# A change to a kernel

A Trainium2 kernel in Tile. Each change is traced through the code before it is run; then its result is given, and at the end why.

## The inputs

From the reference program:

~~~python
kernel_name = 'mk_adj_resnorm_d2_adj_256_6290b1'
~~~

## The kernel

This version passes the check below.

~~~python
import math
from contextlib import ExitStack
import concourse.bass as bass
import concourse.tile as tile
from concourse import mybir
from concourse.masks import make_identity
from concourse._compat import with_exitstack
F32 = mybir.dt.float32
BF16 = mybir.dt.bfloat16
I32 = mybir.dt.int32
U16 = mybir.dt.uint16
AF = mybir.ActivationFunctionType
ALU = mybir.AluOpType
AX = mybir.AxisListType
PSUM = bass.MemoryType.PSUM
EPS = 1e-5
HEADS = 8
FAR = 2.0**120
LIMIT = 1e20
@with_exitstack
def kernel_body(ctx: ExitStack, tc: tile.TileContext, t: dict, out: bass.AP):
    nc = tc.nc
    x, adj = t["x"], t["adj"]
    B, N, D = x.shape
    P = 128
    NQ = N // P
    ND = D // P
    HD = D // HEADS
    HPC = P // HD
    DFF = t["L0_gnn_W1"].shape[1]
    NF = DFF // P
    SCALE = 1.0 / math.sqrt(HD)
    const = ctx.enter_context(tc.tile_pool(name="const", bufs=1))
    ctx.enter_context(nc.allow_non_contiguous_dma(reason="biases, once"))
    ident = const.tile([P, P], F32, name="ident")
    make_identity(nc, ident)
    ident_b = const.tile([P, P], BF16, name="ident_b")
    nc.vector.tensor_copy(ident_b, ident)
    neg_half = const.tile([P, NQ], F32, name="neg_half")
    nc.gpsimd.memset(neg_half, -0.5)
    ones = const.tile([P, HD], F32, name="ones")
    nc.gpsimd.memset(ones, 1.0)
    total = const.tile([P, N // HD], F32, name="total")
    nc.gpsimd.memset(total, 0.0)
    resident = []
    def weight(name):
        w = t[name]
        k, m = w.shape
        w_t = const.tile([P, k // P, m], F32, name=f"w_{name}")
        resident.append((w_t, w.rearrange("(c p) m -> p c m", p=P)))
        return w_t
    def spread(name, start=0, size=D):
        v = t[name]
        v_t = const.tile([P, size], F32, name=f"s_{name}")
        src = bass.AP(tensor=v.tensor, offset=v.offset + start, ap=[[0, P], [1, size]])
        resident.append((v_t, src))
        return v_t
    def column(name, start=0, size=D):
        v_t = const.tile([P, size // P], F32, name=f"c_{name}_{start}")
        resident.append((v_t, t[name][start : start + size].rearrange("(c p) -> p c", p=P)))
        return v_t
    wqkv = weight("L0_gnn_Wqkv")
    proj = [
        (
            [wqkv[:, :, i * D : (i + 1) * D] for i in range(3)],
            column("L0_gnn_bqkv", 0),
            column("L0_gnn_bqkv", D),
            column("L0_gnn_bqkv", 2 * D),
        )
    ]
    wo = [weight("L0_gnn_Wo")]
    bo = [spread("L0_gnn_bo")]
    w1, b1 = weight("L0_gnn_W1"), column("L0_gnn_b1", 0, DFF)
    w2, b2 = weight("L0_gnn_W2"), spread("L0_gnn_b2")
    g1, be1 = spread("L0_gnn_ln1_g"), spread("L0_gnn_ln1_b")
    g2, be2 = spread("L0_gnn_ln2_g"), spread("L0_gnn_ln2_b")
    proj.append(
        (
            [weight(f"L1_gnn_W{c}") for c in "qkv"],
            column("L1_gnn_bq"),
            column("L1_gnn_bk"),
            column("L1_gnn_bv"),
        )
    )
    wo.append(weight("L1_gnn_Wo"))
    bo.append(spread("L1_gnn_bo"))
    bov = [const.tile([P, D], F32, name=f"bov_{layer}") for layer in range(2)]
    def statistics(small, y, n):
        c = y.shape[1]
        mv = small.tile([P, c, 2], F32, tag="mv", name=f"mv_{n}")
        rs = small.tile([P, c], F32, tag="rs", name=f"rs_{n}")
        for i in range(c):
            st = small.tile([P, 6], F32, tag="st", name=f"st_{n}_{i}")
            nc.vector.bn_stats(st, y[:, i, :])
            nc.vector.bn_aggr(mv[:, i, :], st)
        nc.gpsimd.tensor_scalar(rs, mv[:, :, 1], EPS, None, ALU.add)
        nc.gpsimd.tensor_tensor(rs, rs, neg_half[:, :c], ALU.pow)
        return mv, rs
    def norm(small, dst, y, n):
        mv, rs = statistics(small, y, n)
        for i in range(y.shape[1]):
            nc.vector.tensor_scalar(
                dst[:, i, :], y[:, i, :], mv[:, i, 0:1], rs[:, i : i + 1], ALU.subtract, ALU.mult
            )
    def norm_affine(small, dst, y, g, b, n):
        mv, rs = statistics(small, y, n)
        for i in range(y.shape[1]):
            c = small.tile([P, D], F32, tag="cent", name=f"cent_{n}_{i}", bufs=2)
            nc.vector.scalar_tensor_tensor(c, y[:, i, :], mv[:, i, 0:1], g, ALU.subtract, ALU.mult)
            nc.vector.scalar_tensor_tensor(dst[:, i, :], c, rs[:, i : i + 1], b, ALU.mult, ALU.add)
    def plain(pools: ExitStack):
        work = pools.enter_context(tc.tile_pool(name="work", bufs=2))
        small = pools.enter_context(tc.tile_pool(name="small", bufs=4))
        ps_s = pools.enter_context(tc.tile_pool(name="ps_s", bufs=1, space=PSUM))
        ps_a = pools.enter_context(tc.tile_pool(name="ps_a", bufs=1, space=PSUM))
        ps_d = pools.enter_context(tc.tile_pool(name="ps_d", bufs=3, space=PSUM))
        hbm = pools.enter_context(tc.tile_pool(name="hbm", bufs=2, space=bass.MemoryType.DRAM))
        BEATS = ND * NQ
        def value_bias(layer):
            ps = ps_d.tile([P, D], F32, tag="d", name=f"psB_{layer}")
            bv = proj[layer][3]
            for k in range(ND):
                nc.tensor.matmul(
                    ps, bv[:, k : k + 1].to_broadcast([P, P]), wo[layer][:, k, :], start=(k == 0), stop=(k == ND - 1)
                )
            nc.vector.tensor_tensor(bov[layer], ps, bo[layer], ALU.add)
        def add_row(dst, row):
            nc.gpsimd.dma_start(out=dst, in_=row[:, None, :].to_broadcast([P, NQ, D]), accum_op=ALU.add)
        class Absent:
            def __getattr__(self, name):
                return lambda *args, **kw: None
        class Graph:
            def __init__(self, b):
                self.b = b
                self.mv, self.rs, self.pf, self.total = {}, {}, {}, {}
            def tile(self, tag, shape, dtype=F32, **kw):
                t = work.tile([P, *shape], dtype, tag=tag, name=f"{tag}_{self.b}", **kw)
                setattr(self, tag, t)
                return t
            def load(self):
                if not hasattr(self, "x"):
                    nc.sync.dma_start(out=self.tile("x", [NQ, D]), in_=x[self.b].rearrange("(c p) d -> p c d", p=P))
            def again(self):
                if not hasattr(self, "x1"):
                    nc.sync.dma_start(out=self.tile("x1", [NQ, D]), in_=x[self.b].rearrange("(c p) d -> p c d", p=P))
            def cast(self):
                if hasattr(self, "code"):
                    return
                self.code = hbm.tile([N, N], BF16, tag="code", name=f"code_{self.b}")
                nc.gpsimd.dma_start(
                    out=self.code.rearrange("(p c) k -> p (c k)", p=P),
                    in_=adj[self.b].rearrange("(p c) k -> p (c k)", p=P),
                )
            def entries(self):
                if hasattr(self, "m0"):
                    return
                nc.sync.dma_start(
                    out=self.tile("m0", [NQ, N], BF16), in_=self.code.rearrange("(c p) k -> p c k", p=P)
                )
                self.tile("m1", [NQ, N], BF16, bufs=3)
                for i in range(NQ):
                    nc.sync.dma_start_transpose(out=self.m1[:, i, :], in_=self.code[:, i * P : (i + 1) * P])
            def masks(self):
                nc.vector.tensor_tensor(self.m0, self.m0, self.m1, ALU.max)
                diagonal = self.m0.rearrange("p c (k q) -> p (c k) q", q=P)[:, :: NQ + 1, :]
                nc.vector.tensor_tensor(diagonal, diagonal, ident_b[:, None, :].to_broadcast([P, NQ, P]), ALU.max)
                nc.vector.tensor_scalar(self.m0, self.m0, 0.0, None, ALU.is_gt)
                nc.vector.tensor_scalar(self.m1, self.m1, 0.0, None, ALU.not_equal)
            def constants(self, a, b):
                for dst, src in resident[a:b]:
                    nc.sync.dma_start(out=dst, in_=src)
            def once(self):
                if self.b == 0:
                    value_bias(0)
            def once1(self):
                if self.b == 0:
                    value_bias(1)
            def residual(self):
                add_row(self.x1, bov[0])
                add_row(self.x, be2)
            def flip(self, n, i):
                if i == 0:
                    self.tile("v", [NQ, D])
                    self.tile("kT", [ND, N])
                if n > 0:
                    h, j = divmod(i, 2)
                    dst, src = self.flipped(n, h)[:, :, j * P : (j + 1) * P], getattr(self, f"x{n}")[:, i, :]
                    nc.sync.dma_start_transpose(out=dst, in_=src.bitcast(U16))
                elif self.b > 0:
                    src = x[self.b, i * 2 * P : (i + 1) * 2 * P, :]
                    nc.sync.dma_start_transpose(out=self.flipped(0, i), in_=src.bitcast(U16))
            def flipped(self, n, h):
                t = self.x2[:, :2, :] if n == 1 else self.v[:, 2 * h : 2 * h + 2, :]
                return t.rearrange("p c d -> p (c d)").bitcast(U16).rearrange("p (a q) -> p a q", q=2 * P)
            def sorted(self, n, h):
                t = self.x2[:, 2:, :].rearrange("p c d -> p (c d)") if n == 1 else self.kT[:, h, :]
                return t.bitcast(U16).rearrange("p (a q) -> p a q", q=2 * P)
            def sort(self, n, h):
                if n == 0 and self.b == 0:
                    return
                src, dst = self.flipped(n, h), self.sorted(n, h)
                for w in range(2):
                    for i in range(2):
                        nc.sync.dma_start(
                            out=dst[i * P // 2 : (i + 1) * P // 2, w * ND : (w + 1) * ND, :], in_=src[w::2, i::2, :]
                        )
            def join(self, n, h):
                if n == 0 and self.b == 0:
                    self.transpose(self.x, h)
                    return
                if h == 0:
                    self.tile("xT", [ND, N])
                words = self.xT.bitcast(U16).rearrange("p c (q w) -> p c q w", w=2)
                for w in range(2):
                    nc.scalar.copy(
                        words[:, :, h * 2 * P : (h + 1) * 2 * P, w], self.sorted(n, h)[:, w * ND : (w + 1) * ND, :]
                    )
            def transpose(self, src, h):
                if h == 0:
                    self.tile("xT", [ND, N])
                ps = ps_d.tile([P, ND, 2 * P], F32, tag="d", name=f"psT_{self.b}_{h}")
                for c in range(ND):
                    for j in range(2):
                        nc.tensor.transpose(
                            ps[:, c, j * P : (j + 1) * P], src[:, 2 * h + j, c * P : (c + 1) * P], ident
                        )
                nc.scalar.copy(self.xT[:, :, h * 2 * P : (h + 1) * 2 * P], ps)
            def value(self, layer, h):
                if h == 0 and layer != 0:
                    self.tile("v", [NQ, D])
                ps = ps_d.tile([P, 2, D], F32, tag="d", name=f"psV_{self.b}_{h}")
                for j in range(2):
                    at = slice((2 * h + j) * P, (2 * h + j + 1) * P)
                    for i in range(ND):
                        nc.tensor.matmul(
                            ps[:, j, :],
                            self.xT[:, i, at],
                            proj[layer][0][2][:, i, :],
                            start=(i == 0),
                            stop=(i == ND - 1),
                        )
                nc.scalar.copy(self.v[:, 2 * h : 2 * h + 2, :], ps)
            def query_key(self, layer, which, c, h=None):
                tag = ("qT", "kT")[which]
                dst = getattr(self, tag) if c or h or (which and layer == 0) else self.tile(tag, [ND, N])
                w, bias = proj[layer][0][which], proj[layer][1 + which]
                at = slice(0, N) if h is None else slice(h * 2 * P, (h + 1) * 2 * P)
                ps = ps_d.tile([P, at.stop - at.start], F32, tag="d", name=f"psQK_{self.b}_{which}_{c}_{h}")
                for i in range(ND):
                    nc.tensor.matmul(
                        ps, w[:, i, c * P : (c + 1) * P], self.xT[:, i, at], start=(i == 0), stop=(i == ND - 1)
                    )
                nc.scalar.activation(dst[:, c, at], ps, AF.Identity, bias=bias[:, c : c + 1])
            def scores(self, layer, k):
                if k == 0:
                    self.layer, self.p, self.acc = layer, {}, {}
                hg, kc = divmod(k, NQ)
                s = ps_s.tile([P, HPC, N], F32, tag="s", name=f"psS_{self.b}_{k}")
                for j in range(HPC):
                    at = slice(j * HD, (j + 1) * HD)
                    for half in range(2):
                        key = kc * P + half * P // 2
                        nc.tensor.matmul(
                            s[half * P // 2 : (half + 1) * P // 2, j, :],
                            self.kT[at, hg, key : key + P // 2],
                            self.qT[at, hg, :],
                            start=True,
                            stop=True,
                        )
                p = work.tile([P, HPC, N], F32, tag="p", name=f"p_{self.b}_{k}", bufs=8)
                nc.scalar.activation(p, s, AF.Exp, scale=SCALE)
                self.p[k] = p
            def masked(self, layer, k):
                p, m = self.p[k], (self.m0, self.m1)[layer]
                nc.vector.tensor_tensor(p, p, m[:, k % NQ, None, :].to_broadcast([P, HPC, N]), ALU.mult)
            def product(self, k):
                hg, kc = divmod(k, NQ)
                if kc == 0:
                    self.acc[hg] = ps_a.tile([P, N], F32, tag="acc", name=f"psA_{self.b}_{hg}")
                for j in range(HPC):
                    h = hg * HPC + j
                    nc.tensor.matmul(
                        self.acc[hg][j * HD : (j + 1) * HD, :],
                        self.v[:, kc, h * HD : (h + 1) * HD],
                        self.p[k][:, j, :],
                        start=(kc == 0),
                        stop=(kc == NQ - 1),
                    )
                if kc == NQ - 1:
                    if hg == 0:
                        self.tile("cT", [ND, N], bufs=1)
                    nc.scalar.copy(self.cT[:, hg, :], self.acc[hg])
            def pair(self, k):
                if not self.final():
                    nc.gpsimd.dma_start(out=self.p[k], in_=self.p[k + 1], accum_op=ALU.add)
            def fold(self, dst, a, b):
                if not self.final():
                    nc.vector.tensor_tensor(self.p[dst], self.p[a], self.p[b], ALU.add)
            def add(self, dst, a):
                if not self.final():
                    nc.gpsimd.dma_start(out=self.p[dst], in_=self.p[a], accum_op=ALU.add)
            def final(self):
                return self.b == B - 1 and self.layer == 1
            def sums(self, k, hg, first=False, last=False):
                if first:
                    self.total[hg] = ps_d.tile([P, N], F32, tag="d", name=f"psR_{self.b}_{hg}")
                beats = [k]
                if self.final():
                    beats = range(hg * NQ, (hg + 1) * NQ) if last else []
                    first = True
                for i in beats:
                    for j in range(HPC):
                        nc.tensor.matmul(
                            self.total[hg][j * HD : (j + 1) * HD, :],
                            ones,
                            self.p[i][:, j, :],
                            start=first and i == beats[0],
                            stop=last and i == beats[-1],
                        )
            def divide(self, hg):
                sT = small.tile([P, N // HD, HD], F32, tag="sT", name=f"sT_{self.b}_{hg}", bufs=1)
                nc.vector.transpose(sT.rearrange("p a b -> p (a b)"), self.total[hg])
                r = small.tile([P, N // HD], F32, tag="r", name=f"r_{self.b}_{hg}")
                nc.vector.reciprocal(r, sT[:, :, 0])
                nc.gpsimd.tensor_tensor(total, total, sT[:, :, 0], ALU.add)
                nc.gpsimd.tensor_tensor(total, total, r, ALU.add)
                rT = small.tile([P, N], F32, tag="sT", name=f"rT_{self.b}_{hg}", bufs=1)
                nc.vector.transpose(rT, r[:, :, None].to_broadcast([P, N // HD, HD]))
                nc.vector.tensor_tensor(self.cT[:, hg, :], self.cT[:, hg, :], rT, ALU.mult)
            def statistics(self, y, n, i):
                if i == 0:
                    self.mv[n] = small.tile([P, NQ, 2], F32, tag=f"mv{n}", name=f"mv_{self.b}_{n}", bufs=2)
                    self.rs[n] = small.tile([P, NQ, 1], F32, tag=f"rs{n}", name=f"rs_{self.b}_{n}", bufs=2)
                st = small.tile([P, 6], F32, tag="st", name=f"st_{self.b}_{n}_{i}")
                nc.vector.bn_stats(st, y)
                nc.vector.bn_aggr(self.mv[n][:, i, :], st)
            def root(self, n, a, b):
                rs = self.rs[n][:, a:b, :]
                nc.gpsimd.tensor_scalar(rs, self.mv[n][:, a:b, 1:2], EPS, None, ALU.add)
                nc.gpsimd.tensor_tensor(rs, rs, neg_half[:, a:b, None], ALU.pow)
            def mean(self, n, i):
                return self.mv[n][:, i, 0:1]
            def affine(self, dst, y, g, b, n, i):
                c = small.tile([P, D], F32, tag="cent", name=f"cent_{self.b}_{n}_{i}", bufs=1)
                nc.vector.scalar_tensor_tensor(c, y, self.mean(n, i), g, ALU.subtract, ALU.mult)
                nc.vector.scalar_tensor_tensor(dst, c, self.rs[n][:, i, :], b, ALU.mult, ALU.add)
            def residual_statistics(self, psum, r, n, i):
                y = small.tile([P, D], F32, tag="y", name=f"y_{self.b}_{n}_{i}", bufs=4)
                nc.vector.tensor_tensor(y, psum, r[:, i, :], ALU.add)
                self.y[i] = y
                self.statistics(y, n, i)
            def project(self, layer, h):
                if h == 0:
                    self.y, self.po = {}, {}
                ps = ps_d.tile([P, 2, D], F32, tag="d", name=f"psO_{self.b}_{layer}_{h}")
                for j in range(2):
                    at = slice((2 * h + j) * P, (2 * h + j + 1) * P)
                    for k in range(ND):
                        nc.tensor.matmul(
                            ps[:, j, :], self.cT[:, k, at], wo[layer][:, k, :], start=(k == 0), stop=(k == ND - 1)
                        )
                self.po[h] = ps
            def out0(self, i):
                self.residual_statistics(self.po[i // 2][:, i % 2, :], self.x1, 1, i)
            def norm1(self, i):
                self.affine(self.x1[:, i, :], self.y.pop(i), g1, be1, 1, i)
            def hidden(self, h, f):
                if f == 0:
                    self.hT = getattr(self, "hT", {})
                    self.hT[h] = work.tile([P, NF, 2 * P], F32, tag="hT", name=f"hT_{self.b}_{h}", bufs=1)
                ps = ps_d.tile([P, 2, 2 * P], F32, tag="d", name=f"psH_{self.b}_{h}_{f}")
                for j in range(2):
                    at = slice((f + j) * P, (f + j + 1) * P)
                    for c in range(ND):
                        nc.tensor.matmul(
                            ps[:, j, :],
                            w1[:, c, at],
                            self.xT[:, c, h * 2 * P : (h + 1) * 2 * P],
                            start=(c == 0),
                            stop=(c == ND - 1),
                        )
                for j in range(2):
                    nc.scalar.activation(self.hT[h][:, f + j, :], ps[:, j, :], AF.Relu, bias=b1[:, f + j : f + j + 1])
            def residual1(self):
                add_row(self.x1, b2)
                self.tile("x2", [NQ, D])
            def residual2(self):
                add_row(self.x2, bov[1])
            def mlp(self, i):
                h, j = divmod(i, 2)
                ps = ps_d.tile([P, D], F32, tag="d", name=f"psF_{self.b}_{i}")
                for f in range(NF):
                    nc.tensor.matmul(
                        ps, self.hT[h][:, f, j * P : (j + 1) * P], w2[:, f, :], start=(f == 0), stop=(f == NF - 1)
                    )
                self.pf[i] = ps
            def out2(self, i):
                self.residual_statistics(self.pf[i], self.x1, 2, i)
            def norm2(self, i):
                z = small.tile([P, D], F32, tag="z", name=f"z_{self.b}_{i}", bufs=2)
                self.affine(z, self.y.pop(i), g2, self.x[:, i, :], 2, i)
                self.y[i] = z
                self.statistics(z, 3, i)
            def norm3(self, i):
                mean, rs = self.mean(3, i), self.rs[3][:, i, :]
                nc.vector.tensor_scalar(self.x2[:, i, :], self.y.pop(i), mean, rs, ALU.subtract, ALU.mult)
            def out1(self, i):
                self.residual_statistics(self.po[i // 2][:, i % 2, :], self.x2, 4, i)
            def offset(self, a, b):
                if a == 0:
                    self.ms = small.tile([P, NQ, 1], F32, tag="ms", name=f"ms_{self.b}", bufs=2)
                nc.vector.scalar_tensor_tensor(
                    self.ms[:, a:b, :], self.mv[4][:, a:b, 0:1], -1.0, self.rs[4][:, a:b, :], ALU.mult, ALU.mult
                )
            def norm4(self, i):
                nc.scalar.activation(
                    self.x2[:, i, :], self.y.pop(i), AF.Identity, bias=self.ms[:, i, :], scale=self.rs[4][:, i, :]
                )
            def store(self):
                nc.sync.dma_start(out=out[self.b].rearrange("(c p) d -> p c d", p=P), in_=self.x2)
        graphs = [Absent()] * 3 + [Graph(b) for b in range(B)] + [Absent()] * 4
        def period(a, b, c, d, e):
            c.scores(0, 0)
            a.fold(3, 6, 7)
            b.hidden(1, 0)
            b.hidden(1, 2)
            c.scores(0, 1)
            c.masked(0, 0)
            b.hidden(1, 4)
            b.hidden(1, 6)
            c.masked(0, 1)
            a.fold(3, 3, 4)
            c.once()
            c.scores(0, 2)
            c.masked(0, 2)
            b.mlp(3)
            b.out2(3)
            a.sums(3, 1, first=True, last=True)
            a.product(7)
            c.scores(0, 3)
            c.product(0)
            b.mlp(2)
            c.residual()
            a.divide(1)
            b.root(2, 3, 4)
            a.project(1, 0)
            c.scores(0, 4)
            b.transpose(b.x2, 0)
            b.norm2(3)
            c.masked(0, 3)
            c.pair(0)
            b.out2(2)
            b.root(3, 3, 4)
            b.root(2, 2, 3)
            b.norm3(3)
            a.out1(0)
            a.project(1, 1)
            b.norm2(2)
            c.scores(0, 5)
            c.product(1)
            b.root(3, 2, 3)
            c.product(2)
            c.product(3)
            a.out1(1)
            c.masked(0, 4)
            b.norm3(2)
            c.scores(0, 7)
            c.masked(0, 5)
            b.transpose(b.x2, 1)
            b.query_key(1, 1, 0, 0)
            c.product(4)
            a.out1(3)
            a.out1(2)
            c.pair(2)
            a.root(4, 0, 2)
            c.pair(4)
            c.scores(0, 6)
            c.masked(0, 7)
            a.offset(0, 2)
            b.query_key(1, 0, 0, 0)
            c.masked(0, 6)
            c.fold(2, 2, 0)
            b.query_key(1, 1, 0, 1)
            a.norm4(0)
            a.norm4(1)
            b.query_key(1, 0, 0, 1)
            b.query_key(1, 1, 1)
            b.scores(1, 0)
            c.fold(3, 6, 7)
            c.product(5)
            c.product(6)
            a.root(4, 2, 4)
            a.offset(2, 4)
            c.product(7)
            c.sums(2, 0, first=True, last=True)
            b.scores(1, 2)
            b.query_key(1, 0, 1)
            d.entries()
            c.fold(3, 3, 4)
            c.divide(0)
            d.load()
            d.flip(0, 0)
            d.sort(0, 0)
            d.again()
            d.flip(0, 1)
            c.sums(3, 1, first=True, last=True)
            b.masked(1, 2)
            b.scores(1, 1)
            c.divide(1)
            e.cast()
            b.residual2()
            b.value(1, 0)
            b.masked(1, 0)
            a.norm4(3)
            a.norm4(2)
            b.value(1, 1)
            c.once1()
            b.masked(1, 1)
            b.scores(1, 5)
            c.project(0, 0)
            c.project(0, 1)
            b.scores(1, 3)
            c.out0(0)
            c.out0(1)
            c.root(1, 0, 2)
            c.norm1(0)
            c.norm1(1)
            b.product(0)
            b.product(1)
            b.product(2)
            d.join(0, 0)
            c.out0(3)
            c.out0(2)
            b.scores(1, 7)
            d.sort(0, 1)
            c.transpose(c.x1, 0)
            a.store()
            d.value(0, 0)
            b.scores(1, 6)
            c.hidden(0, 0)
            b.pair(0)
            b.masked(1, 3)
            c.root(1, 2, 4)
            b.pair(2)
            c.hidden(0, 2)
            d.masks()
            c.norm1(2)
            c.norm1(3)
            b.masked(1, 5)
            d.join(0, 1)
            c.hidden(0, 4)
            c.hidden(0, 6)
            b.masked(1, 7)
            b.masked(1, 6)
            b.scores(1, 4)
            c.transpose(c.x1, 1)
            d.query_key(0, 1, 0)
            d.value(0, 1)
            d.query_key(0, 0, 0)
            d.query_key(0, 0, 1)
            c.mlp(0)
            d.query_key(0, 1, 1)
            c.residual1()
            c.mlp(1)
            b.product(3)
            b.fold(2, 2, 0)
            b.masked(1, 4)
            c.out2(0)
            c.out2(1)
            b.sums(2, 0, first=True, last=True)
            c.root(2, 0, 2)
            b.product(4)
            b.product(5)
            c.norm2(0)
            c.norm2(1)
            b.product(6)
            c.root(3, 0, 2)
            b.pair(4)
            c.norm3(1)
            c.norm3(0)
            b.divide(0)
        def opening(a, b, c, d):
            a.load()
            a.constants(0, 4)
            a.flip(0, 0)
            a.constants(4, 6)
            a.constants(17, 20)
            a.join(0, 0)
            a.constants(10, 12)
            a.join(0, 1)
            a.query_key(0, 0, 0)
            a.query_key(0, 1, 0)
            a.value(0, 0)
            a.scores(0, 0)
            b.flip(0, 0)
            a.cast()
            a.entries()
            a.query_key(0, 1, 1)
            b.sort(0, 0)
            a.scores(0, 1)
            a.constants(20, 22)
            a.masks()
            a.again()
            b.flip(0, 1)
            b.sort(0, 1)
            a.flip(0, 1)
            a.value(0, 1)
            a.masked(0, 0)
            a.masked(0, 1)
            a.scores(0, 3)
            a.query_key(0, 0, 1)
            a.scores(0, 2)
            a.masked(0, 2)
            a.masked(0, 3)
            a.once()
            a.product(0)
            b.join(0, 0)
            a.scores(0, 4)
            a.product(1)
            a.product(2)
            a.scores(0, 5)
            a.masked(0, 4)
            a.once1()
            a.masked(0, 5)
            a.product(3)
            a.scores(0, 6)
            a.pair(0)
            a.constants(12, 14)
            b.value(0, 0)
            b.join(0, 1)
            a.product(4)
            a.scores(0, 7)
            a.pair(2)
            a.masked(0, 6)
            a.product(5)
            a.masked(0, 7)
            b.value(0, 1)
            a.sort(0, 1)
            a.pair(4)
            b.query_key(0, 1, 0)
            b.query_key(0, 0, 0)
            b.cast()
            a.fold(2, 2, 0)
            a.fold(3, 6, 7)
            b.scores(0, 0)
            a.fold(3, 3, 4)
            a.sums(2, 0, first=True, last=True)
            a.product(6)
            b.scores(0, 1)
            a.residual()
            a.product(7)
            a.sums(3, 1, first=True, last=True)
            a.divide(0)
            a.divide(1)
            b.scores(0, 2)
            b.query_key(0, 1, 1)
            a.project(0, 0)
            a.out0(0)
            a.out0(1)
            b.scores(0, 3)
            b.query_key(0, 0, 1)
            a.project(0, 1)
            b.entries()
            a.root(1, 0, 2)
            a.constants(6, 8)
            a.constants(14, 17)
            a.constants(8, 10)
            a.norm1(0)
            a.norm1(1)
            a.out0(3)
            a.out0(2)
            b.once()
            c.flip(0, 0)
            b.load()
            a.root(1, 2, 4)
            b.again()
            a.transpose(a.x1, 0)
            b.masks()
            b.masked(0, 0)
            a.norm1(3)
            a.norm1(2)
            b.masked(0, 2)
            b.scores(0, 4)
            b.masked(0, 1)
            b.masked(0, 3)
            a.hidden(0, 0)
            a.hidden(0, 2)
            a.hidden(0, 4)
            a.hidden(0, 6)
            b.scores(0, 7)
            b.once1()
            a.transpose(a.x1, 1)
            a.mlp(0)
            a.mlp(1)
            a.residual1()
            b.scores(0, 5)
            b.product(0)
            b.product(1)
            b.product(2)
            b.product(3)
            a.hidden(1, 0)
            b.residual()
            b.masked(0, 4)
            a.out2(0)
            a.out2(1)
            a.root(2, 0, 2)
            a.hidden(1, 6)
            a.hidden(1, 2)
            a.hidden(1, 4)
            b.scores(0, 6)
            a.norm2(0)
            a.norm2(1)
            b.masked(0, 5)
            a.root(3, 0, 2)
            a.norm3(0)
            a.norm3(1)
            b.masked(0, 7)
            b.pair(0)
            c.cast()
            b.pair(2)
            a.transpose(a.x2, 0)
            a.mlp(3)
            a.out2(3)
            b.masked(0, 6)
            a.root(2, 3, 4)
            a.mlp(2)
            a.out2(2)
            a.norm2(3)
            a.root(2, 2, 3)
            b.product(4)
            b.product(5)
            b.product(6)
            b.product(7)
            a.value(1, 0)
            a.norm2(2)
            a.root(3, 3, 4)
            a.root(3, 2, 3)
            b.pair(4)
            a.query_key(1, 1, 0, 0)
            a.norm3(2)
            a.norm3(3)
            a.sort(0, 0)
            c.sort(0, 0)
            c.flip(0, 1)
            c.sort(0, 1)
            c.entries()
            c.load()
            c.again()
            a.transpose(a.x2, 1)
            b.fold(3, 6, 7)
            b.fold(2, 2, 0)
            c.join(0, 0)
            a.query_key(1, 0, 0, 0)
            a.query_key(1, 0, 0, 1)
            a.query_key(1, 1, 0, 1)
            c.value(0, 0)
            a.scores(1, 0)
            a.query_key(1, 0, 1)
            a.query_key(1, 1, 1)
            a.scores(1, 1)
            b.fold(3, 3, 4)
            c.join(0, 1)
            a.masked(1, 0)
            b.sums(2, 0, first=True, last=True)
            b.sums(3, 1, first=True, last=True)
            b.divide(0)
            b.divide(1)
            a.product(0)
            a.scores(1, 2)
            c.value(0, 1)
            c.query_key(0, 0, 0)
            a.scores(1, 3)
            a.value(1, 1)
            a.masked(1, 1)
            a.masked(1, 2)
            a.masked(1, 3)
            b.project(0, 0)
            c.query_key(0, 0, 1)
            b.project(0, 1)
            b.out0(0)
            b.out0(1)
            a.scores(1, 4)
            a.product(1)
            d.cast()
            a.pair(0)
            a.residual2()
            b.root(1, 0, 2)
            a.product(2)
            a.product(3)
            b.norm1(1)
            b.norm1(0)
            a.scores(1, 6)
            b.out0(3)
            b.out0(2)
            b.transpose(b.x1, 0)
            c.query_key(0, 1, 0)
            c.masks()
            a.scores(1, 5)
            b.root(1, 2, 4)
            a.pair(2)
            b.hidden(0, 0)
            b.norm1(2)
            a.masked(1, 6)
            b.norm1(3)
            a.masked(1, 5)
            a.fold(2, 2, 0)
            a.masked(1, 4)
            b.hidden(0, 6)
            b.hidden(0, 4)
            b.hidden(0, 2)
            c.query_key(0, 1, 1)
            a.scores(1, 7)
            b.transpose(b.x1, 1)
            b.mlp(0)
            b.mlp(1)
            b.residual1()
            a.masked(1, 7)
            b.out2(0)
            a.product(4)
            a.sums(2, 0, first=True, last=True)
            b.out2(1)
            b.root(2, 0, 2)
            a.product(5)
            a.product(6)
            b.norm2(0)
            b.norm2(1)
            b.root(3, 0, 2)
            a.divide(0)
            a.pair(4)
            b.norm3(1)
            b.norm3(0)
        def closing(a, b, c):
            c.scores(0, 0)
            b.hidden(1, 0)
            b.hidden(1, 4)
            c.scores(0, 2)
            a.product(7)
            b.hidden(1, 2)
            c.scores(0, 1)
            b.hidden(1, 6)
            b.transpose(b.x2, 0)
            c.scores(0, 3)
            a.fold(3, 6, 7)
            c.masked(0, 0)
            a.fold(3, 3, 4)
            a.sums(3, 1, first=True, last=True)
            c.product(0)
            c.masked(0, 1)
            c.masked(0, 2)
            c.product(1)
            c.scores(0, 4)
            b.mlp(3)
            c.scores(0, 5)
            c.once1()
            c.masked(0, 3)
            c.pair(0)
            a.divide(1)
            c.masked(0, 4)
            b.out2(3)
            b.mlp(2)
            c.masked(0, 5)
            b.out2(2)
            b.root(2, 3, 4)
            a.project(1, 0)
            c.scores(0, 6)
            c.product(2)
            b.root(2, 2, 3)
            c.pair(2)
            a.project(1, 1)
            a.out1(0)
            b.norm2(3)
            b.norm2(2)
            c.product(3)
            c.scores(0, 7)
            b.root(3, 3, 4)
            b.root(3, 2, 3)
            c.product(4)
            a.out1(3)
            b.norm3(3)
            b.norm3(2)
            a.out1(1)
            a.out1(2)
            a.root(4, 0, 2)
            b.transpose(b.x2, 1)
            b.query_key(1, 0, 0, 0)
            b.query_key(1, 1, 0, 0)
            c.pair(4)
            b.query_key(1, 0, 0, 1)
            c.masked(0, 7)
            c.fold(2, 2, 0)
            c.masked(0, 6)
            a.offset(0, 2)
            c.fold(3, 6, 7)
            c.fold(3, 3, 4)
            b.query_key(1, 1, 1)
            b.scores(1, 0)
            c.sums(2, 0, first=True, last=True)
            b.query_key(1, 0, 1)
            b.scores(1, 1)
            c.product(5)
            c.residual()
            c.product(6)
            a.root(4, 2, 4)
            c.product(7)
            c.once()
            b.scores(1, 5)
            a.norm4(0)
            c.sums(3, 1, first=True, last=True)
            c.divide(0)
            a.offset(2, 4)
            c.divide(1)
            b.value(1, 0)
            a.norm4(2)
            a.norm4(3)
            b.scores(1, 4)
            c.project(0, 0)
            c.out0(0)
            b.query_key(1, 1, 0, 1)
            c.out0(1)
            c.root(1, 0, 2)
            b.value(1, 1)
            b.scores(1, 3)
            c.norm1(1)
            a.norm4(1)
            c.norm1(0)
            c.project(0, 1)
            c.transpose(c.x1, 0)
            c.out0(2)
            c.out0(3)
            b.scores(1, 6)
            c.root(1, 2, 4)
            c.hidden(0, 0)
            c.hidden(0, 4)
            c.hidden(0, 6)
            c.hidden(0, 2)
            b.masked(1, 3)
            c.norm1(3)
            c.norm1(2)
            b.scores(1, 2)
            c.transpose(c.x1, 1)
            c.mlp(1)
            c.mlp(0)
            b.masked(1, 6)
            b.masked(1, 4)
            b.masked(1, 5)
            b.masked(1, 1)
            c.residual1()
            c.out2(0)
            c.out2(1)
            c.hidden(1, 0)
            b.masked(1, 2)
            c.root(2, 0, 2)
            b.masked(1, 0)
            c.norm2(0)
            c.norm2(1)
            c.hidden(1, 4)
            c.hidden(1, 6)
            c.hidden(1, 2)
            b.product(0)
            a.store()
            b.product(1)
            b.product(2)
            c.mlp(3)
            b.pair(0)
            c.root(3, 0, 2)
            c.out2(3)
            c.norm3(1)
            c.norm3(0)
            c.root(2, 3, 4)
            b.pair(2)
            c.mlp(2)
            c.transpose(c.x2, 0)
            c.norm2(3)
            c.out2(2)
            c.root(3, 3, 4)
            c.root(2, 2, 3)
            b.product(3)
            c.norm3(3)
            c.norm2(2)
            c.root(3, 2, 3)
            b.scores(1, 7)
            b.product(4)
            c.norm3(2)
            b.product(5)
            c.query_key(1, 0, 0, 0)
            c.transpose(c.x2, 1)
            b.masked(1, 7)
            b.pair(4)
            b.fold(2, 2, 0)
            b.fold(3, 6, 7)
            c.query_key(1, 1, 0, 0)
            c.query_key(1, 0, 0, 1)
            c.query_key(1, 1, 0, 1)
            c.scores(1, 0)
            b.product(6)
            b.sums(2, 0, first=True, last=True)
            b.product(7)
            c.scores(1, 3)
            c.value(1, 0)
            b.fold(3, 3, 4)
            b.divide(0)
            b.sums(3, 1, first=True, last=True)
            c.scores(1, 2)
            c.query_key(1, 1, 1)
            b.divide(1)
            b.residual2()
            c.residual2()
            c.masked(1, 3)
            c.masked(1, 2)
            c.scores(1, 1)
            c.query_key(1, 0, 1)
            c.masked(1, 1)
            c.value(1, 1)
            c.scores(1, 5)
            b.project(1, 0)
            c.masked(1, 0)
            c.masked(1, 5)
            c.scores(1, 7)
            b.out1(0)
            c.masked(1, 7)
            c.product(0)
            c.sums(2, 0, first=True, last=True)
            b.out1(1)
            c.scores(1, 4)
            c.masked(1, 4)
            b.project(1, 1)
            c.scores(1, 6)
            c.product(1)
            c.masked(1, 6)
            c.product(2)
            c.product(3)
            c.product(4)
            c.divide(0)
            b.root(4, 0, 2)
            c.product(5)
            c.sums(3, 1, first=True, last=True)
            b.offset(0, 2)
            b.norm4(1)
            b.norm4(0)
            c.product(6)
            c.product(7)
            c.divide(1)
            c.project(1, 0)
            b.out1(3)
            b.out1(2)
            b.root(4, 2, 4)
            c.out1(0)
            b.offset(2, 4)
            c.out1(1)
            c.project(1, 1)
            b.norm4(3)
            c.out1(2)
            b.norm4(2)
            c.root(4, 0, 2)
            c.out1(3)
            c.offset(0, 2)
            c.norm4(0)
            c.root(4, 2, 4)
            b.store()
            c.norm4(1)
            c.offset(2, 4)
            c.norm4(2)
            c.norm4(3)
            c.store()
        with tc.manual_schedule():
            opening(*graphs[3:7])
            for k in range(2, B + -1):
                period(*graphs[k + 1 : k + 6])
            closing(*graphs[B + 0 : B + 3])
    with ExitStack() as pools:
        plain(pools)
    def general(pools: ExitStack):
        work = pools.enter_context(tc.tile_pool(name="g_work", bufs=1))
        small = pools.enter_context(tc.tile_pool(name="g_small", bufs=2))
        ps_s = pools.enter_context(tc.tile_pool(name="g_ps_s", bufs=1, space=PSUM))
        ps_t = pools.enter_context(tc.tile_pool(name="g_ps_t", bufs=2, space=PSUM))
        ps_a = pools.enter_context(tc.tile_pool(name="g_ps_a", bufs=1, space=PSUM))
        def plus_row(src, row, n):
            r = work.tile([P, NQ, D], F32, tag="xb", name=f"g_xb_{n}")
            nc.gpsimd.tensor_tensor(r, src, row[:, None, :].to_broadcast([P, NQ, D]), ALU.add)
            return r
        def transposed(src, n):
            r = work.tile([P, ND, N], F32, tag="xT", name=f"g_xT_{n}")
            for c in range(ND):
                ps = ps_t.tile([P, N], F32, tag="t", name=f"g_psT_{n}_{c}")
                for k in range(NQ):
                    nc.tensor.transpose(ps[:, k * P : (k + 1) * P], src[:, k, c * P : (c + 1) * P], ident)
                nc.scalar.copy(r[:, c, :], ps)
            return r
        def masks(a_t):
            m1 = work.tile([P, NQ, N], BF16, tag="m1", name="g_m1")
            nc.vector.tensor_scalar(m1, a_t, 0.0, -FAR, ALU.is_equal, ALU.mult)
            edge = work.tile([P, NQ, N], BF16, tag="edge", name="g_edge")
            nc.vector.tensor_scalar(edge, a_t, 0.0, None, ALU.is_gt)
            m0 = work.tile([P, NQ, N], BF16, tag="m0", name="g_m0")
            for i in range(NQ):
                ps = ps_t.tile([P, N], F32, tag="t", name=f"g_psM_{i}")
                here = slice(i * P, (i + 1) * P)
                nc.tensor.matmul(ps, ident_b, edge[:, i, :], start=True, stop=False)
                for k in range(NQ):
                    nc.tensor.matmul(ps[:, k * P : (k + 1) * P], edge[:, k, here], ident_b, start=False, stop=False)
                nc.tensor.matmul(ps[:, here], ident_b, ident_b, start=False, stop=True)
                nc.vector.tensor_scalar(m0[:, i, :], ps, 0.0, -FAR, ALU.is_equal, ALU.mult)
            return m0, m1
        def attention(xT, layer, mask, after):
            (wq, wk, wv), bq, bk, _ = proj[layer]
            n = f"g{layer}"
            qT = work.tile([P, ND, N], F32, tag="qT", name=f"qT_{n}")
            kT = work.tile([P, ND, N], F32, tag="kT", name=f"kT_{n}")
            v = work.tile([P, NQ, D], F32, tag="v", name=f"v_{n}")
            for c in range(ND):
                for dst, w, bias, scale in ((qT, wq, bq, SCALE), (kT, wk, bk, 1.0)):
                    ps = ps_t.tile([P, N], F32, tag="t", name=f"psQK_{n}_{c}")
                    for i in range(ND):
                        nc.tensor.matmul(
                            ps, w[:, i, c * P : (c + 1) * P], xT[:, i, :], start=(i == 0), stop=(i == ND - 1)
                        )
                    nc.vector.tensor_scalar(dst[:, c, :], ps, bias[:, c : c + 1], scale, ALU.add, ALU.mult)
            for c in range(NQ):
                ps = ps_t.tile([P, N], F32, tag="t", name=f"psV_{n}_{c}")
                for i in range(ND):
                    nc.tensor.matmul(
                        ps[:, :D], xT[:, i, c * P : (c + 1) * P], wv[:, i, :], start=(i == 0), stop=(i == ND - 1)
                    )
                nc.scalar.copy(v[:, c, :], ps[:, :D])
            for i in range(NQ):
                acc = ps_a.tile([P, D], F32, tag="a", name=f"psA_{n}_{i}")
                top = small.tile([P, HEADS], F32, tag="top", name=f"top_{n}_{i}")
                total = small.tile([P, HEADS], F32, tag="sum", name=f"sum_{n}_{i}")
                for h in range(HEADS):
                    at = slice((h % HPC) * HD, (h % HPC + 1) * HD)
                    s = ps_s.tile([P, N], F32, tag="s", name=f"psS_{n}_{i}_{h}")
                    nc.tensor.matmul(s, ident_b, mask[:, i, :], start=True, stop=False)
                    nc.tensor.matmul(
                        s, qT[at, h // HPC, i * P : (i + 1) * P], kT[at, h // HPC, :], start=False, stop=True
                    )
                    nc.vector.tensor_reduce(top[:, h : h + 1], s, AX.X, ALU.max, negate=True)
                    p = work.tile([P, N], F32, tag="p", name=f"p_{n}_{i}_{h}")
                    nc.scalar.activation(p, s, AF.Exp, bias=top[:, h : h + 1], accum_out=total[:, h : h + 1])
                    ps = ps_t.tile([P, N], F32, tag="t", name=f"psP_{n}_{i}_{h}")
                    for k in range(NQ):
                        nc.tensor.transpose(ps[:, k * P : (k + 1) * P], p[:, k * P : (k + 1) * P], ident)
                    pT = work.tile([P, N], F32, tag="pT", name=f"pT_{n}_{i}_{h}")
                    nc.scalar.copy(pT, ps)
                    for k in range(NQ):
                        nc.tensor.matmul(
                            acc[:, h * HD : (h + 1) * HD],
                            pT[:, k * P : (k + 1) * P],
                            v[:, k, h * HD : (h + 1) * HD],
                            start=(k == 0),
                            stop=(k == NQ - 1),
                        )
                rec = small.tile([P, HEADS], F32, tag="rec", name=f"rec_{n}_{i}")
                nc.vector.reciprocal(rec, total)
                c = small.tile([P, HEADS, HD], F32, tag="ctx", name=f"ctx_{n}_{i}")
                nc.vector.tensor_tensor(
                    c,
                    acc.rearrange("p (h d) -> p h d", d=HD),
                    rec[:, :, None].to_broadcast([P, HEADS, HD]),
                    ALU.mult,
                )
                cf = c.rearrange("p h d -> p (h d)")
                ps = ps_t.tile([P, N], F32, tag="t", name=f"psC_{n}_{i}")
                for k in range(ND):
                    nc.tensor.transpose(ps[:, k * P : (k + 1) * P], cf[:, k * P : (k + 1) * P], ident)
                cT = small.tile([P, D], F32, tag="ctxT", name=f"ctxT_{n}_{i}")
                nc.scalar.copy(cT, ps[:, :D])
                ps = ps_t.tile([P, N], F32, tag="t", name=f"psO_{n}_{i}")
                for k in range(ND):
                    nc.tensor.matmul(
                        ps[:, :D], cT[:, k * P : (k + 1) * P], wo[layer][:, k, :], start=(k == 0), stop=(k == ND - 1)
                    )
                after(i, ps[:, :D], top)
        with tc.For_i(0, B, 1) as b:
            a_t = work.tile([P, NQ, N], I32, tag="adj", name="g_adj")
            x_t = work.tile([P, NQ, D], F32, tag="x", name="g_x")
            nc.sync.dma_start(out=x_t, in_=x[bass.ds(b, 1)].rearrange("o (c p) d -> p (o c) d", p=P))
            nc.sync.dma_start(out=a_t, in_=adj[bass.ds(b, 1)].rearrange("o (c p) k -> p (o c) k", p=P))
            m0, m1 = masks(a_t)
            xb = plus_row(x_t, bov[0], "0")
            x1 = work.tile([P, NQ, D], F32, tag="x1", name="g_x1")
            def first_norm(i, y, top):
                r = small.tile([P, 1, D], F32, tag="y", name=f"g_y_{i}")
                nc.vector.tensor_tensor(r[:, 0, :], y, xb[:, i, :], ALU.add)
                norm_affine(small, x1[:, i : i + 1, :], r, g1, be1, f"g_1_{i}")
            attention(transposed(x_t, "0"), 0, m0, first_norm)
            x1T = transposed(x1, "1")
            x1b = plus_row(x1, b2, "1")
            hT = work.tile([P, NF, N], F32, tag="hT", name="g_hT")
            for f in range(NF):
                ps = ps_t.tile([P, N], F32, tag="t", name=f"g_psH_{f}")
                for c in range(ND):
                    nc.tensor.matmul(
                        ps, w1[:, c, f * P : (f + 1) * P], x1T[:, c, :], start=(c == 0), stop=(c == ND - 1)
                    )
                nc.scalar.activation(hT[:, f, :], ps, AF.Relu, bias=b1[:, f : f + 1])
            x2 = work.tile([P, NQ, D], F32, tag="x2", name="g_x2")
            for i in range(NQ):
                ps = ps_t.tile([P, N], F32, tag="t", name=f"g_psF_{i}")
                for f in range(NF):
                    nc.tensor.matmul(
                        ps[:, :D], hT[:, f, i * P : (i + 1) * P], w2[:, f, :], start=(f == 0), stop=(f == NF - 1)
                    )
                r = small.tile([P, 1, D], F32, tag="y", name=f"g_yf_{i}")
                nc.vector.tensor_tensor(r[:, 0, :], ps[:, :D], x1b[:, i, :], ALU.add)
                z = small.tile([P, 1, D], F32, tag="z", name=f"g_z_{i}")
                norm_affine(small, z, r, g2, be2, f"g_2_{i}")
                nc.gpsimd.tensor_tensor(z[:, 0, :], z[:, 0, :], x_t[:, i, :], ALU.add)
                norm(small, x2[:, i : i + 1, :], z, f"g_3_{i}")
            x2b = plus_row(x2, bov[1], "2")
            o = work.tile([P, NQ, D], F32, tag="o", name="g_o")
            def last_norm(i, y, top):
                nan = small.tile([P, 1], F32, tag="nan", name=f"g_nan_{i}")
                nc.gpsimd.tensor_scalar(nan, top[:, 0:1], FAR / 2, 3e38, ALU.is_ge, ALU.mult)
                nc.gpsimd.tensor_scalar(nan, nan, 3e38, 0.0, ALU.mult, ALU.mult)
                r = small.tile([P, 1, D], F32, tag="y", name=f"g_yl_{i}")
                nc.vector.scalar_tensor_tensor(r[:, 0, :], y, nan, x2b[:, i, :], ALU.add, ALU.add)
                norm(small, o[:, i : i + 1, :], r, f"g_4_{i}")
            attention(transposed(x2, "2"), 1, m1, last_norm)
            nc.sync.dma_start(out=out[bass.ds(b, 1)].rearrange("o (c p) d -> p (o c) d", p=P), in_=o)
    held = const.tile([1, 1], I32, name="held")
    with ExitStack() as pools:
        ps_f = pools.enter_context(tc.tile_pool(name="ps_f", bufs=1, space=PSUM))
        row = const.tile([P, 1], F32, name="total_row")
        nc.vector.tensor_reduce(row, total, AX.X, ALU.add)
        ps = ps_f.tile([1, 1], F32, name="ps_total")
        nc.tensor.matmul(ps, row, ones[:, 0:1], start=True, stop=True)
        nc.vector.tensor_scalar(held, ps, LIMIT, None, ALU.is_lt)
    with tc.If(nc.values_load(held, min_val=0, max_val=1) < 1):
        with ExitStack() as pools:
            general(pools)
_WEIGHTS = ["L0_gnn_Wqkv", "L0_gnn_Wo", "L0_gnn_W1", "L0_gnn_W2", "L1_gnn_Wq", "L1_gnn_Wk", "L1_gnn_Wv", "L1_gnn_Wo"]
_INS = [
    "x", "adj", "L0_gnn_bqkv", "L0_gnn_bo", "L0_gnn_ln1_g", "L0_gnn_ln1_b", "L0_gnn_b1", "L0_gnn_b2",
    "L0_gnn_ln2_g", "L0_gnn_ln2_b", "L1_gnn_bq", "L1_gnn_bk", "L1_gnn_bv", "L1_gnn_bo",
]
def kernel(**inputs):
    import numpy as _np
    import concourse.bacc as _bacc
    import concourse.tile as _tile
    from concourse import mybir as _mybir
    from concourse.bass_utils import run_bass_kernel_spmd as _run
    nc = _bacc.Bacc("TRN2", target_bir_lowering=False, num_devices=1)
    arrays, args = {}, {}
    for name in _INS + _WEIGHTS:
        a = _np.asarray(inputs[name])
        a = _np.ascontiguousarray(a.T if name in _WEIGHTS else a)
        arrays[f"in_{name}_dram"] = a
        args[name] = nc.dram_tensor(f"in_{name}_dram", a.shape, _mybir.dt.from_np(a.dtype), kind="ExternalInput").ap()
    out = nc.dram_tensor("out_0_dram", arrays["in_x_dram"].shape, _mybir.dt.float32, kind="ExternalOutput").ap()
    with _tile.TileContext(nc) as tc:
        kernel_body(tc, args, out)
    r = _run(nc, [arrays], core_ids=[0])
    return r.results[0]["out_0_dram"]
~~~

## The check

Each version is built for the chip and then run in the instruction-level simulator with its race detector on. The run must end, and the outputs must be finite and agree with the reference within bounds. A version can fail by a data race, a semaphore race, a deadlock, NaN or inf, wrong values, a read of memory that it has not written, or a refusal by the build. The simulator fills memory that was never written with NaN and refuses most reads of bytes that still belong to an earlier tile. Tile gives a tile its slot at its first write; tiles of one tag take their slots in the order in which the code first writes them, while other ready work may be reordered; a deadlock over slots is found when the kernel is built.

## Change 1, to the kernel above

~~~diff
--- before.py
+++ after.py
@@ -255,20 +255,20 @@
                 if k == 0:
                     self.layer, self.p, self.acc = layer, {}, {}
                 hg, kc = divmod(k, NQ)
-                s = ps_s.tile([P, HPC, N], F32, tag="s", name=f"psS_{self.b}_{k}")
-                for j in range(HPC):
-                    at = slice(j * HD, (j + 1) * HD)
-                    for half in range(2):
-                        key = kc * P + half * P // 2
+                p = work.tile([P, HPC, N], F32, tag="p", name=f"p_{self.b}_{k}", bufs=8)
+                for part in range(2):
+                    here = slice(part * N // 2, (part + 1) * N // 2)
+                    s = ps_s.tile([P, HPC, N // 2], F32, tag="s", name=f"psS_{self.b}_{k}_{part}", bufs=2)
+                    for j in range(HPC):
+                        at = slice(j * HD, (j + 1) * HD)
                         nc.tensor.matmul(
-                            s[half * P // 2 : (half + 1) * P // 2, j, :],
-                            self.kT[at, hg, key : key + P // 2],
-                            self.qT[at, hg, :],
+                            s[:, j, :],
+                            self.kT[at, hg, kc * P : (kc + 1) * P],
+                            self.qT[at, hg, here],
                             start=True,
                             stop=True,
                         )
-                p = work.tile([P, HPC, N], F32, tag="p", name=f"p_{self.b}_{k}", bufs=8)
-                nc.scalar.activation(p, s, AF.Exp, scale=SCALE)
+                    nc.scalar.activation(p[:, :, here], s, AF.Exp, scale=SCALE)
                 self.p[k] = p
             def masked(self, layer, k):
                 p, m = self.p[k], (self.m0, self.m1)[layer]
~~~

### Trace

1. The diff has one hunk, in `Graph.scores`.
- The `p` tile (`tag="p"`, `bufs=8`) is now created before the matmuls.
- The single PSUM tile `s` of shape `[P, HPC, N]` becomes two tiles of shape `[P, HPC, N // 2]`, tag `"s"`, `bufs=2`, one per `part`.
- The split over key halves (`half`, 64 output partitions) is replaced by a split over query halves (`here`); each matmul writes all 128 partitions.
- The Exp activation runs once per part into `p[:, :, here]`.

2. Shapes. The name ends in `256`, and `HEADS = 8`. The schedule uses `hidden(h, f)` with f up to 6 plus j, so NF = 8. It uses `norm1(0..3)` and `h * 2 * P` for h in 0..1, so NQ = 4 and N = 512. It uses `scores(layer, 0..7)` with `BEATS = ND * NQ`, so ND = 2 and D = 256. Then HD = 32 and HPC = 128 / 32 = 4. The input shapes are not printed; these values are read off the schedule.

3. PSUM space before. `s` is `[128, 4, 512]` fp32: 4 × 2048 B = 8 KiB, 4 banks, one slot. `acc` is `[128, 512]` fp32, 1 bank. `ps_d` has 3 slots; its largest tiles are `[P, ND, 2*P]` = 2 × 256 × 4 = 2048 B, 1 bank each. Total 4 + 1 + 3 = 8 banks.

4. PSUM space after. `s` is `[128, 4, 256]` fp32: 4 × 1024 B = 4096 B, 2 banks per slot, 2 slots, 4 banks. Total is again 4 + 1 + 3 = 8. The per-tile `bufs=` override is already used on pools in this kernel. Space fits exactly, and SBUF use is unchanged.

5. Values. For k = 0: hg = 0, kc = 0. Part 0 has `here` = 0:256, part 1 has 256:512. For j = 0..3, `lhsT` is `kT[32j:32j+32, 0, 0:128]` (K = 32, M = 128) and `rhs` is `qT[32j:32j+32, 0, here]` (256 columns). The output `s[:, j, :]` is 128 keys × 256 queries. For k = 5: hg = 1, kc = 1, keys 128:256. For k = 7: hg = 1, kc = 3, keys 384:512, within N. Before, half 0 gave keys `kc*P` to `kc*P+64` on partitions 0:64 and half 1 the next 64 on 64:128: the same partition-to-key map. Both parts together fill all of `p`, so `masked`, `product` and `sums` read written bytes. The arithmetic is unchanged.

6. Accumulation flags. Every matmul has `start=True, stop=True`. Two of them now share a bank, so the second start clears written-bits over the first's columns. The Trainium skill, page "PSUM — Partial Sum Buffer", states that the first-matmul flag clears bits only, not data, and untouched bytes stay readable. Nothing accumulates later onto `s`, so this does no harm.

7. Slots and ordering. Part 0 takes one `"s"` slot, part 1 the other; each is freed after its `activation`. The next `scores` call reuses them once the Exp has read them. The `p` slot is given at the first write, the part-0 activation, at the same point in code order as before. If it must wait for a `p` slot, part 0's `s` and part 1's `s` are held, and the next `scores` matmuls wait, just as with the earlier single tile. No new cycle over slots appears.

8. Row tiles. The operands start at partition `j * HD` = 0, 32, 64, 96. The Trainium skill, page "TensorE: Matmul & The Clock Gate", states that the tile row comes from the operands' start partition, and that K = 32 matmuls sliced at 32i land in distinct row groups and run concurrently, starting a few ns apart. So j = 0..3 are four different row tiles, overlapping in time.

9. Banks per row tile, before. `s[.., j, :]` covered bytes j × 2048 to (j+1) × 2048 of the tile: bank j. Each row tile had its own bank. The two `half` matmuls of one j shared that bank, but with the same row tile and different partitions (0:64, 64:128), so different column tiles. This layout kept row tiles apart.

10. Banks per row tile, after. `s[:, j, :]` covers bytes j × 1024 to (j+1) × 1024:
- j = 0: 0–1023, bank 0 of the slot
- j = 1: 1024–2047, bank 0
- j = 2: 2048–3071, bank 1
- j = 3: 3072–4095, bank 1

Each output spans partitions 0:128, all four quadrants. Row tile 0 and row tile 32 write the same bank × quadrant; so do row tiles 64 and 96.

11. Does anything order j = 0 against j = 1? The loop `for j in range(HPC)` issues the four `nc.tensor.matmul` calls back to back, with no instruction between them. They write disjoint columns and read `kT` and `qT` only, so no data dependency links them. Tile gives two TensorE instructions queue order only, which suffices except across row tiles, and asks for a separate bank per row tile. The PSUM page already cited states that different row tiles may not access one bank at the same time, that software must synchronise them, and that two such writes into one bank × quadrant raised the collision error at 4 or more fp32 columns per matmul. Here each has 256. In-order start and end do not prevent overlap in time. The conflict stands, first at `a.scores(0, 0)` in `opening`, part 0, j = 1.

12. Remaining places. The activation reads `s` as `[128, 4, 256]` across 2 banks and writes the strided `p[:, :, here]`, fp32 in SBUF, element-aligned; ScalarE may read PSUM. It depends on all four matmuls of its part through the tile. While ScalarE reads part 0's slot, TensorE writes part 1's slot, and two live tiles never share a bank. Each matmul output of 256 fp32 lies inside one bank. These close.

13. Weighing. Space, values, written bytes and slots all close. The one fault is the PSUM bank shared by concurrent row tiles (j = 0/1 and j = 2/3) with nothing ordering them, present in every `scores` call on every schedule. The forecast is a PSUM bank conflict reported as a data race at the first `scores` call; a build-time check of the same rule is the less likely form.

Verdict before the run: it fails with a data race (chance of passing: 17 in 100).

### Result

The version failed with a data race.

~~~text
PsumBankConflict: PSUM bank conflict (core 0): PE WRITE(psS_0_0_0_158) and the earlier PE WRITE(psS_0_0_0_158) both use PSUM bank 0, partitions 0-31, and nothing orders them: the earlier instruction is PE instruction #17 and engine PE is only synchronized with PE instructions through #12. PSUM collision: two Tensor Engine matmuls from different row tiles (stationary operands at SBUF partitions 0 and 32, tiling mode 32x128) write the same PSUM bank quadrant (partitions 0-127 and 0-127) without ordering. The PE array runs different row tiles of one tiling mode concurrently; on trn2 this is NRT error 1004 (PSUM_COLLISION) at 4 or more fp32 columns per matmul and silently wrong sums at 1-2 columns.
Prior Instruction I-159 :  PE Matmult wait:S[Activation_49]>=4 out=[dt.float32@psS_0_0_0_158_set:[[1024, 128], [1, 256]]] in=[dt.float32@qT_0_142_set:[[1024, 32], [1, 256]], dt.float32@kT_0_121_set:[[1024, 32], [1, 128]]] start_tensor_calc=True stop_tensor_calc=True tile_size=(32, 128) tile_position=(0, 0) 
Current Instruction I-160 :  PE Matmult out=[dt.float32@psS_0_0_0_158_set+256:[[1024, 128], [1, 256]]] in=[dt.float32@qT_0_142_set+32768:[[1024, 32], [1, 256]], dt.float32@kT_0_121_set+32768:[[1024, 32], [1, 128]]] start_tensor_calc=True stop_tensor_calc=True tile_size=(32, 128) tile_position=(32, 0) 
~~~

## Trying a fix

Steps 10 and 11 found it: I-159 (row tile 0) and I-160 (row tile 32, `+256`) share bank 0 unordered. Each `j` needs its own bank; halving `s` by heads at full `N` supplies that and keeps the two 2-bank slots.

~~~diff
--- before.py
+++ after.py
@@ -258,16 +258,16 @@
                 p = work.tile([P, HPC, N], F32, tag="p", name=f"p_{self.b}_{k}", bufs=8)
                 for part in range(2):
-                    here = slice(part * N // 2, (part + 1) * N // 2)
-                    s = ps_s.tile([P, HPC, N // 2], F32, tag="s", name=f"psS_{self.b}_{k}_{part}", bufs=2)
-                    for j in range(HPC):
-                        at = slice(j * HD, (j + 1) * HD)
+                    here = slice(part * HPC // 2, (part + 1) * HPC // 2)
+                    s = ps_s.tile([P, HPC // 2, N], F32, tag="s", name=f"psS_{self.b}_{k}_{part}", bufs=2)
+                    for j in range(HPC // 2):
+                        at = slice((here.start + j) * HD, (here.start + j + 1) * HD)
                         nc.tensor.matmul(
                             s[:, j, :],
                             self.kT[at, hg, kc * P : (kc + 1) * P],
-                            self.qT[at, hg, here],
+                            self.qT[at, hg, :],
                             start=True,
                             stop=True,
                         )
-                    nc.scalar.activation(p[:, :, here], s, AF.Exp, scale=SCALE)
+                    nc.scalar.activation(p[:, here, :], s, AF.Exp, scale=SCALE)
                 self.p[k] = p
             def masked(self, layer, k):
~~~

Each `s[:, j, :]` becomes 512 fp32, exactly one bank, so heads 0 and 1 use two banks of one slot and heads 2 and 3 the other slot's. Reuse of a slot waits for its Exp, which waits for its matmuls. PSUM stays at 4 + 1 + 3 = 8 banks, and both parts fill `p`. The remaining risk is a second fault hidden by this first stop, such as a later race; the unchanged order of slots makes that unlikely. Chance of passing: 92 in 100.

The patched version passed the check.

The pass confirms that with each head's output in a bank of its own the conflict is gone, and that no other fault shows in this check; the patched version was not run on a chip. The patch cures the fault and adds no order between the matmuls. It keeps two slots, one Exp per part and 128-partition outputs, but gives up the split over query halves: each part now holds two heads at all 512 queries.

## Why change 1 failed

The rule that decides the case comes from the Trainium skill, page "PSUM — Partial Sum Buffer": different row tiles may not write one bank at the same time, and software must keep them apart.

The slices `at = slice(j * HD, (j + 1) * HD)` also stand in the original kernel. What protected them there was the full `N` in `[P, HPC, N]`, which gave each j a whole 2048 B bank.

A chip would be harmed too: that page reports the collision error at 4 or more fp32 columns, and the failing matmuls write far more.

The trace in hindsight. Step 10 decided it, with step 8 supplying the row tiles and step 11 the missing order; all three hold. One remark is false: step 2 says that the name ends in `256`, but `kernel_name` ends in `6290b1`, with `256` before it. The shapes come from the schedule, so nothing rests on it. The message agrees with the inferred HD = 32, and shows the 128 keys and 256 query columns of step 5. The result settles step 13's doubt: the race detector reports the fault, the build does not refuse it. The j = 2/3 conflict in bank 1 was not reached; the patched version lacks it. A deadlock over slots is found when the kernel is built, and the failing version was built, so the build bears out step 7's claim that no cycle over slots appears. Its run stopped too early to test step 12. The patched version's pass supports the use of two `"s"` slots, but its Exp writes whole heads.

To carry over. When a PSUM tile written by matmuls from different row tiles is shrunk or reshaped, recompute the byte offset and the partitions of each row tile's output. Check that no two row tiles of one tiling mode write the same quadrant of one 2 KiB bank unless something beyond queue order puts one write after the other.
